# Guarding the shared PSUM bank of the row-pick and final-output matmuls in a hand-synchronised DLRM tower kernel

A Trainium2 kernel in raw Bass, reviewed for correctness before it was run.

## The reference

~~~python
import numpy as np
import jax
import jax.numpy as jnp
def _softmax(x, axis=-1):
    return jax.nn.softmax(x, axis=axis)
def _gelu(x):
    return jax.nn.gelu(x, approximate=True)
def _silu(x):
    return jax.nn.silu(x)
def _sigmoid(x):
    return jax.nn.sigmoid(x)
def _layernorm(x, axis=-1, eps=1e-05):
    m = jnp.mean(x, axis=axis, keepdims=True)
    v = jnp.var(x, axis=axis, keepdims=True)
    return (x - m) / jnp.sqrt(v + eps)
def _scatter_add(tgt, idx, src, axis=0):
    return tgt.at[idx].add(src)
def _segment_sum(src, seg, n):
    return jax.ops.segment_sum(src, seg, n)
kernel_name = 'mk_dlrm_tower_d1_rec_r8_b48892'
def setup_inputs(seed: int=0):
    np.random.seed(seed)
    _w = jnp.asarray
    def _rec_inputs():
        import jax
        import jax.numpy as jnp
        _tk = jax.random.key(seed)
        ids = jnp.stack([jax.random.randint(jax.random.fold_in(_tk, 200 + f), (2048,), 0, v, jnp.int32) for f, v in enumerate([1000, 1000, 12500, 1250, 12500, 1250, 125000, 1000, 1000, 1250, 1000, 1250, 1000, 1000, 1000, 1250, 1000, 1000, 12500, 12500, 1000, 12500, 1000, 12500, 1250, 12500])], axis=1)
        tbl_0 = 0.05 * jax.random.normal(jax.random.fold_in(_tk, 500 + 0), (1000, 128), jnp.float32)
        tbl_1 = 0.05 * jax.random.normal(jax.random.fold_in(_tk, 500 + 1), (1000, 128), jnp.float32)
        tbl_2 = 0.05 * jax.random.normal(jax.random.fold_in(_tk, 500 + 2), (12500, 128), jnp.float32)
        tbl_3 = 0.05 * jax.random.normal(jax.random.fold_in(_tk, 500 + 3), (1250, 128), jnp.float32)
        tbl_4 = 0.05 * jax.random.normal(jax.random.fold_in(_tk, 500 + 4), (12500, 128), jnp.float32)
        tbl_5 = 0.05 * jax.random.normal(jax.random.fold_in(_tk, 500 + 5), (1250, 128), jnp.float32)
        tbl_6 = 0.05 * jax.random.normal(jax.random.fold_in(_tk, 500 + 6), (125000, 128), jnp.float32)
        tbl_7 = 0.05 * jax.random.normal(jax.random.fold_in(_tk, 500 + 7), (1000, 128), jnp.float32)
        tbl_8 = 0.05 * jax.random.normal(jax.random.fold_in(_tk, 500 + 8), (1000, 128), jnp.float32)
        tbl_9 = 0.05 * jax.random.normal(jax.random.fold_in(_tk, 500 + 9), (1250, 128), jnp.float32)
        tbl_10 = 0.05 * jax.random.normal(jax.random.fold_in(_tk, 500 + 10), (1000, 128), jnp.float32)
        tbl_11 = 0.05 * jax.random.normal(jax.random.fold_in(_tk, 500 + 11), (1250, 128), jnp.float32)
        tbl_12 = 0.05 * jax.random.normal(jax.random.fold_in(_tk, 500 + 12), (1000, 128), jnp.float32)
        tbl_13 = 0.05 * jax.random.normal(jax.random.fold_in(_tk, 500 + 13), (1000, 128), jnp.float32)
        tbl_14 = 0.05 * jax.random.normal(jax.random.fold_in(_tk, 500 + 14), (1000, 128), jnp.float32)
        tbl_15 = 0.05 * jax.random.normal(jax.random.fold_in(_tk, 500 + 15), (1250, 128), jnp.float32)
        tbl_16 = 0.05 * jax.random.normal(jax.random.fold_in(_tk, 500 + 16), (1000, 128), jnp.float32)
        tbl_17 = 0.05 * jax.random.normal(jax.random.fold_in(_tk, 500 + 17), (1000, 128), jnp.float32)
        tbl_18 = 0.05 * jax.random.normal(jax.random.fold_in(_tk, 500 + 18), (12500, 128), jnp.float32)
        tbl_19 = 0.05 * jax.random.normal(jax.random.fold_in(_tk, 500 + 19), (12500, 128), jnp.float32)
        tbl_20 = 0.05 * jax.random.normal(jax.random.fold_in(_tk, 500 + 20), (1000, 128), jnp.float32)
        tbl_21 = 0.05 * jax.random.normal(jax.random.fold_in(_tk, 500 + 21), (12500, 128), jnp.float32)
        tbl_22 = 0.05 * jax.random.normal(jax.random.fold_in(_tk, 500 + 22), (1000, 128), jnp.float32)
        tbl_23 = 0.05 * jax.random.normal(jax.random.fold_in(_tk, 500 + 23), (12500, 128), jnp.float32)
        tbl_24 = 0.05 * jax.random.normal(jax.random.fold_in(_tk, 500 + 24), (1250, 128), jnp.float32)
        tbl_25 = 0.05 * jax.random.normal(jax.random.fold_in(_tk, 500 + 25), (12500, 128), jnp.float32)
        _rk = jax.random.fold_in(_tk, 7)
        r_dense_features = -0.000292821 + 1.00034 * jax.random.normal(jax.random.fold_in(_rk, 101), (2048, 128), jnp.float32)
        W_top1 = 0.0405887 * jax.random.normal(jax.random.fold_in(_tk, 801), (607, 512), jnp.float32)
        W_top2 = 0.0441942 * jax.random.normal(jax.random.fold_in(_tk, 802), (512, 256), jnp.float32)
        W_top3 = 0.0625 * jax.random.normal(jax.random.fold_in(_tk, 803), (256, 1), jnp.float32)
        b_top1 = jnp.zeros((512,), jnp.float32)
        b_top2 = jnp.zeros((256,), jnp.float32)
        return (r_dense_features, ids, tbl_0, tbl_1, tbl_2, tbl_3, tbl_4, tbl_5, tbl_6, tbl_7, tbl_8, tbl_9, tbl_10, tbl_11, tbl_12, tbl_13, tbl_14, tbl_15, tbl_16, tbl_17, tbl_18, tbl_19, tbl_20, tbl_21, tbl_22, tbl_23, tbl_24, tbl_25, W_top1, b_top1, W_top2, b_top2, W_top3)
    r_dense_features, ids, tbl_0, tbl_1, tbl_2, tbl_3, tbl_4, tbl_5, tbl_6, tbl_7, tbl_8, tbl_9, tbl_10, tbl_11, tbl_12, tbl_13, tbl_14, tbl_15, tbl_16, tbl_17, tbl_18, tbl_19, tbl_20, tbl_21, tbl_22, tbl_23, tbl_24, tbl_25, W_top1, b_top1, W_top2, b_top2, W_top3 = _rec_inputs()
    def _L0_rec_setup():
        import jax, jax.numpy as jnp
        import numpy as np
        F = 26
        _TRIU_I, _TRIU_J = np.triu_indices(F + 1, k=1)
        key = jax.random.key(seed)
        k1, k2 = jax.random.split(key)
        B, D = (4096, 128)
        dense_features = jax.random.normal(k1, (B, D), dtype=jnp.float32)
        sparse_features = jax.random.normal(k2, (B, F, D), dtype=jnp.float32)
        return {'dense_features': dense_features, 'sparse_features': sparse_features}
    _L0_rec_all = _L0_rec_setup()
    _L0_rec_in = {k: v for k, v in _L0_rec_all.items() if k in ()}
    del _L0_rec_all
    return {'r_dense_features': r_dense_features, 'ids': ids, 'tbl_0': tbl_0, 'tbl_1': tbl_1, 'tbl_2': tbl_2, 'tbl_3': tbl_3, 'tbl_4': tbl_4, 'tbl_5': tbl_5, 'tbl_6': tbl_6, 'tbl_7': tbl_7, 'tbl_8': tbl_8, 'tbl_9': tbl_9, 'tbl_10': tbl_10, 'tbl_11': tbl_11, 'tbl_12': tbl_12, 'tbl_13': tbl_13, 'tbl_14': tbl_14, 'tbl_15': tbl_15, 'tbl_16': tbl_16, 'tbl_17': tbl_17, 'tbl_18': tbl_18, 'tbl_19': tbl_19, 'tbl_20': tbl_20, 'tbl_21': tbl_21, 'tbl_22': tbl_22, 'tbl_23': tbl_23, 'tbl_24': tbl_24, 'tbl_25': tbl_25, 'W_top1': W_top1, 'b_top1': b_top1, 'W_top2': W_top2, 'b_top2': b_top2, 'W_top3': W_top3}
def reference(r_dense_features, ids, tbl_0, tbl_1, tbl_2, tbl_3, tbl_4, tbl_5, tbl_6, tbl_7, tbl_8, tbl_9, tbl_10, tbl_11, tbl_12, tbl_13, tbl_14, tbl_15, tbl_16, tbl_17, tbl_18, tbl_19, tbl_20, tbl_21, tbl_22, tbl_23, tbl_24, tbl_25, W_top1, b_top1, W_top2, b_top2, W_top3):
    import jax
    import jax.numpy as jnp
    def _L0_rec_ref(dense_features, sparse_features):
        import jax, jax.numpy as jnp
        import numpy as np
        F = 26
        _TRIU_I, _TRIU_J = np.triu_indices(F + 1, k=1)
        combined = jnp.concatenate([dense_features[:, None, :], sparse_features], axis=1)
        interactions = jnp.einsum('bfd,bgd->bfg', combined, combined)
        interactions_flat = interactions[:, _TRIU_I, _TRIU_J]
        return jnp.concatenate([dense_features, interactions_flat], axis=1)
    e = jnp.stack([tbl_0[ids[:, 0]], tbl_1[ids[:, 1]], tbl_2[ids[:, 2]], tbl_3[ids[:, 3]], tbl_4[ids[:, 4]], tbl_5[ids[:, 5]], tbl_6[ids[:, 6]], tbl_7[ids[:, 7]], tbl_8[ids[:, 8]], tbl_9[ids[:, 9]], tbl_10[ids[:, 10]], tbl_11[ids[:, 11]], tbl_12[ids[:, 12]], tbl_13[ids[:, 13]], tbl_14[ids[:, 14]], tbl_15[ids[:, 15]], tbl_16[ids[:, 16]], tbl_17[ids[:, 17]], tbl_18[ids[:, 18]], tbl_19[ids[:, 19]], tbl_20[ids[:, 20]], tbl_21[ids[:, 21]], tbl_22[ids[:, 22]], tbl_23[ids[:, 23]], tbl_24[ids[:, 24]], tbl_25[ids[:, 25]]], axis=1)
    z = _L0_rec_ref(r_dense_features, e)
    z = z.reshape(z.shape[0], -1)
    h = jnp.concatenate([z, r_dense_features], axis=1)
    h = jnp.maximum(h @ W_top1 + b_top1, 0.0)
    h = jnp.maximum(h @ W_top2 + b_top2, 0.0)
    y = h @ W_top3
    return y
_drawn_inputs = setup_inputs
def setup_inputs(seed=0):
    import zlib
    import numpy as np
    out = dict(_drawn_inputs(seed))
    spreads = {'b_top1': (0.0, 0.1), 'b_top2': (0.0, 0.1)}
    factors = {}
    for name, (base, spread) in spreads.items():
        noise = np.random.default_rng([zlib.crc32(name.encode()), seed]).standard_normal(out[name].shape)
        drawn = base * np.exp(spread * noise) if base else spread * noise
        out[name] = jnp.asarray(drawn.astype(out[name].dtype))
    for name, factor in factors.items():
        out[name] = (out[name] * factor).astype(out[name].dtype)
    return out
~~~

## The kernel before

This version failed with a data race:

~~~text
PsumBankConflict: PSUM bank conflict (core 0): PE WRITE(ps_pick_y) and the earlier DVE READ(ps_pick_y) both use PSUM bank 1, partitions 0-31, and nothing orders them: the earlier instruction is DVE instruction #186 and engine PE is only synchronized with DVE instructions through #185. Two engines may not access one 2048-byte PSUM bank within the same 32-partition quadrant at the same time, reads included and whether or not their bytes overlap (here partitions 0-127 on DVE and 0-127 on PE): the bank is one single-ported RAM per partition and the hardware does not arbitrate. On trn2 the NEFF runs to completion and NRT reports TRAINIUM_NC_ERROR_TYPE_PSUM_COLLISION (NRT_EXEC_COMPLETED_WITH_ERR, code 1004), a colliding read can return corrupted data and a colliding Activation or DVE write is mostly dropped; measured for every pairing of a PE write, an Activation read or write and a DVE read or write in one block, clean across quadrants and across banks. Order the two with a semaphore wait, or put them on different banks. (neuron-cc's scheduler fences such pairs, in a pass concourse does not run; Tile serializes the accesses to each PSUM bank.)
Prior Instruction I-2726 : DVE TensorCopy out=[dt.float32@y_all_set:R[DVE_tmp_2733][[16, 128], [1, 2]]] in=[dt.float32@ps_pick_y_set+256:[[512, 128], [1, 2]]]  update:S[s_y]++1
[cut]
~~~

~~~python
from contextlib import ExitStack
import concourse.bass as bass
from concourse import mybir
F32 = mybir.dt.float32
F16 = mybir.dt.float16
F32R = mybir.dt.float32r
I32 = mybir.dt.int32
ALU = mybir.AluOpType
ACT = mybir.ActivationFunctionType
P = 128
BATCH, D = 2048, 128
VOCAB = [1000, 1000, 12500, 1250, 12500, 1250, 125000, 1000, 1000, 1250, 1000, 1250, 1000,
         1000, 1000, 1250, 1000, 1000, 12500, 12500, 1000, 12500, 1000, 12500, 1250, 12500]
H1, H2 = 512, 256
SLOTS = len(VOCAB) + 1
COLS = SLOTS - 1
PAIRS = SLOTS * COLS // 2
PAIR_START = [c * COLS - c * (c - 1) // 2 for c in range(COLS)]
PICKED = [12, 13, 14, 16, 17, 22]
NX = len(PICKED)
ROWS = 1000
VP, VQ = 125, ROWS // 125
assert all(VOCAB[f] == ROWS for f in PICKED)
HI, LO = 0, 1
BATCHES = [(0, 1, 4), (4, 1, 4), (8, 1, 4), (12, 4, 2), (19, 1, 4), (24, 1, 3)]
NB = len(BATCHES)
HB = NB // 2
assert NB % 2 == 0
ARRIVING = [s + k * step for s, step, count in BATCHES for k in range(count)]
PLACE = [sum(x[2] for x in BATCHES[:b]) for b in range(NB)]
NG = len(ARRIVING) - 1
assert sorted(ARRIVING + [f + 1 for f in PICKED]) == list(range(SLOTS))
TILES = BATCH // P
TP = 2
PHASES = TILES // TP
NS = TP * P
RING = 4
ROUNDS = TILES // RING
assert RING == 2 * TP
GT = P // 4
GROUPS = TP * GT
PITCH = 32
KZ = PAIRS // 3
M1, M2 = H1 // P, H2 // P
PIECES = NX + 4
U_Z, U_ZT, U_H1, U_H2 = 0, 4, 6, 8
USES = 9
V, S = 0, 1
EMPTIER = [S, V, S, V, V, V, S, S, S]
CHUNKS = [range(0, 4), range(0), range(4, 6), range(6, 7), range(7, 8), range(8, 9)]
assert len(CHUNKS) == NX
FIRST_TILE = [range(0), range(0), range(0), range(0, 2), range(2, 4), range(4, 6)]
SECOND_TILE = [range(0, 2), range(2, 4), range(4, 5), range(5, 6), range(0)]
SECOND_AT_START = [range(0)] * 4 + [range(NB)]
assert len(FIRST_TILE) == NX
def even(batches):
    return [b for b in batches if b % 2 == 0]
def odd(batches):
    return [b for b in batches if b % 2 == 1]
def emptied(engine, uses):
    return sum(e == engine for e in EMPTIER[:uses])
def dlrm_tower(nc, dense, ids, tables, w1_in, b1_in, w2_in, b2_in, w3_in, out):
    with ExitStack() as ctx:
        def sb(name, shape, dt):
            return ctx.enter_context(nc.sbuf_tensor(name, shape, dt))
        def psum(name, shape):
            return ctx.enter_context(nc.psum_tensor(name, shape, F32))
        def sem(name):
            return ctx.enter_context(nc.semaphore(name))
        ident = sb("ident", [P, P], F32)
        ident16 = sb("ident16", [P, P], F16)
        vocab_i = sb("vocab_i", [P, VQ], I32)
        vocab_f = sb("vocab_f", [P, VQ], F32)
        ids_all = sb("ids_all", [P, TILES, len(VOCAB)], I32)
        ids16 = sb("ids16", [P, NX, TILES], F16)
        ids_phase = sb("ids_phase", [P, NX, TP], F16)
        ids_tile = sb("ids_tile", [P, RING, len(VOCAB)], I32)
        arrived = sb("arrived", [P, RING, NG + 1, D], F32)
        cols = sb("cols", [P, TP, P, PITCH], F32)
        pairs = sb("pairs", [GROUPS, 4, PAIRS], F32)
        ids_wide = sb("ids_wide", [P, 2, NS], F16)
        onehot = sb("onehot", [P, 2, VQ, NS], F32R)
        table = sb("table", [P, NX, 2, VQ * D], F32R)
        h1_full = sb("h1_full", [P, M1, NS], F32)
        h2 = sb("h2", [P, M2, NS], F32)
        w1 = sb("w1", [P, 2, 4, M1, P], F32R)
        w2 = sb("w2", [P, 2, M1, M2, P], F32R)
        with nc.sbuf_tensor("prod", [P, COLS, GROUPS], F32) as prod:
            pass
        h1 = sb("h1", [P, 2, M1, NS], F32R)
        with nc.sbuf_tensor("raw", [P, 2, VQ * D], F32) as raw:
            pass
        pairs_t = sb("pairs_t", [P, 2, 3, NS], F32R)
        dense_t = sb("dense_t", [P, 2, NS], F32R)
        w3 = sb("w3", [P, M2], F32)
        b1 = sb("b1", [P, M1], F32)
        b2 = sb("b2", [P, M2], F32)
        y_all = sb("y_all", [P, TILES], F32)
        ps_ids = psum("ps_ids", [P, NS])
        ps_pick_y = psum("ps_pick_y", [P, 2, NS])
        ps_pick, ps_y = ps_pick_y[:, 0, :], ps_pick_y[:, 1, 0:TP]
        ps_tr = psum("ps_tr", [P, 2, 4 * P])
        ps_prod = psum("ps_prod", [P, 4, 4, P])
        s_raw = [sem("s_raw0"), sem("s_raw1")]
        s_sum = sem("s_sum")
        s_hi = sem("s_hi")
        s_lo = sem("s_lo")
        s_ids = sem("s_ids")
        s_ids16 = sem("s_ids16")
        s_ident = sem("s_ident")
        s_ident0 = sem("s_ident0")
        s_const = sem("s_const")
        s_small = sem("s_small")
        s_zero = sem("s_zero")
        s_phase = sem("s_phase")
        s_idt = [sem(f"s_idt{k}") for k in range(RING)]
        s_dense = [sem(f"s_dense{k}") for k in range(RING)]
        s_rows = [sem(f"s_rows{k}") for k in range(RING)]
        s_wide_ps = sem("s_wide_ps")
        s_wide = sem("s_wide")
        s_onehot = sem("s_onehot")
        s_pick = sem("s_pick")
        s_picked = sem("s_picked")
        s_tr = sem("s_tr")
        s_cols = [sem("s_cols_v"), sem("s_cols_s")]
        s_prod_ps = sem("s_prod_ps")
        s_prod = [sem("s_prod_v"), sem("s_prod_s")]
        s_dense_hi = sem("s_dense_hi")
        s_dense_lo = sem("s_dense_lo")
        s_pairs_hi = sem("s_pairs_hi")
        s_h1_hi = sem("s_h1_hi")
        s_h1_lo = sem("s_h1_lo")
        s_tail_ps = sem("s_tail_ps")
        s_tail = [sem("s_tail_v"), sem("s_tail_s")]
        s_y_ps = sem("s_y_ps")
        s_y = sem("s_y")
        s_turn = sem("s_turn")
        s_turn_pe = sem("s_turn_pe")
        s_out = sem("s_out")
        ids_rows = ids.rearrange("(p t) f -> p t f", t=TILES)
        dense_rows = dense.rearrange("(p t) d -> p t d", t=TILES)
        def batch_columns(t, b):
            s0, step, count = BATCHES[b]
            return cols[:, t, :, s0:s0 + (count - 1) * step + 1:step].rearrange("d p s -> d s p")
        def empty_batch(engine, copy, me, n, t, b):
            count = BATCHES[b][2]
            engine.wait_ge(s_tr, (n * TP + t) * NB + b + 1)
            copy(batch_columns(t, b), ps_tr[:, b % 2, 0:count * P].rearrange("d (s p) -> d s p", s=count)
                 ).then_inc(s_cols[me], 1)
        def empty_products(copy, t, h, done):
            b = 2 * (h % 2)
            g = t * GT + 8 * h
            for j in range(4):
                at = slice(32 * j, 32 * j + 32)
                for_j = ps_prod[at, b:b + 2, :, j * COLS:(j + 1) * COLS].rearrange("r b g c -> r (b g) c")
                last = copy(prod[at, :, g:g + 8].rearrange("r c g -> r g c"), for_j)
            last.then_inc(done, 1)
        def empty_pairs(copy, u, done):
            for c in range(8 * u, min(8 * u + 8, COLS)):
                half = slice(GROUPS * (c % 2), GROUPS * (c % 2) + GROUPS)
                bank = ps_prod[half, u % 4, (c % 8) // 2].rearrange("g (j r) -> g j r", j=4)
                start, n = PAIR_START[c], COLS - c
                last = copy(pairs[:, :, start:start + n], bank[:, :, c + 1:SLOTS])
            last.then_inc(done, 1)
        def pair_rows(u):
            thirds = range(2) if u == U_ZT else range(2, 3)
            bank = ps_prod[0:KZ, u % 4].rearrange("k a b -> k (a b)")[:, 0:len(thirds) * NS]
            return thirds, bank.rearrange("k (z j g) -> k z j g", z=len(thirds), j=4)
        def pair_part(part, thirds):
            dst = pairs_t[0:KZ, part, thirds[0]:thirds[-1] + 1, :]
            return dst.rearrange("k z (g j) -> k z j g", j=4)
        def piece(i):
            buf = raw[:, i % 2, :]
            if i < NX:
                return buf[0:VP], table[0:VP, i, HI, :], table[0:VP, i, LO, :]
            if i < NX + 3:
                k0, count, rows = [(0, 1, P), (1, 2, KZ), (3, 1, KZ)][i - NX]
                src = buf[0:rows, 0:count * H1].rearrange("p (k j m) -> p k m j", k=count, m=M1)
                return src, w1[0:rows, HI, k0:k0 + count], w1[0:rows, LO, k0:k0 + count]
            src = buf.rearrange("p (k j m) -> p k m j", k=M1, m=M2)
            return src, w2[:, HI], w2[:, LO]
        block = ctx.enter_context(nc.Block())
        @block.sync
        def _(sp):
            sp.dma_start(ids_all[:], ids_rows).then_inc(s_ids, 16)
            def load_tile(r, k, first):
                if not first:
                    sp.wait_ge(s_rows[k], 16 * NG * r)
                sp.dma_start(ids_tile[:, k, :], ids_rows[:, bass.ds(r * RING + k, 1), :].rearrange("p a f -> p (a f)")
                             ).then_inc(s_idt[k], 16)
                if not first:
                    sp.wait_ge(s_tr, (r - 1) * RING * NB + (k + 1) * NB)
                sp.dma_start(arrived[:, k, 0, :], dense_rows[:, bass.ds(r * RING + k, 1), :].rearrange("p a d -> p (a d)")
                             ).then_inc(s_dense[k], 16)
            def load_piece(i):
                if i >= 2:
                    sp.wait_ge(s_lo, i - 1)
                buf = raw[:, i % 2, :]
                if i < NX:
                    sp.dma_start(buf[0:VP], tables[PICKED[i]].rearrange("(p q) d -> p (q d)", q=VQ)
                                 ).then_inc(s_raw[i % 2], 16)
                elif i == NX:
                    sp.dma_start(buf[:, 0:H1], w1_in[0:D, :]).then_inc(s_raw[i % 2], 16)
                    sp.dma_start(buf[:, H1:2 * H1], w1_in[D + PAIRS:, :]).then_inc(s_raw[i % 2], 16)
                elif i < NX + 3:
                    k0, count = [(0, 2), (2, 1)][i - NX - 1]
                    sp.dma_start(buf[0:KZ, 0:count * H1].rearrange("p (k h) -> p k h", k=count),
                                 w1_in[D + k0 * KZ:D + (k0 + count) * KZ, :].rearrange("(k p) h -> p k h", p=KZ)
                                 ).then_inc(s_raw[i % 2], 16)
                else:
                    sp.dma_start(buf, w2_in.rearrange("(p m) h -> p (m h)", m=M1)).then_inc(s_raw[i % 2], 16)
            load_tile(0, 0, True)
            load_piece(0)
            load_tile(0, 1, True)
            sp.dma_start(w3[:], w3_in.rearrange("(p m) o -> p (m o)", m=M2)).then_inc(s_small, 16)
            sp.dma_start(b1[:], b1_in.rearrange("(p m) -> p m", m=M1)).then_inc(s_small, 16)
            sp.dma_start(b2[:], b2_in.rearrange("(p m) -> p m", m=M2)).then_inc(s_small, 16)
            for i in range(1, PIECES):
                load_piece(i)
                if i < RING - 1:
                    load_tile(0, i + 1, True)
            with sp.Fori(1, ROUNDS) as r:
                for k in range(RING):
                    load_tile(r, k, False)
            sp.wait_ge(s_y, PHASES)
            sp.dma_start(out.rearrange("(p t) o -> p (t o)", t=TILES), y_all[:]).then_inc(s_out, 16)
            sp.wait_ge(s_out, 16)
        @block.gpsimd
        def _(pool):
            nc.gpsimd.memset(ident[:], 0.0).then_inc(s_ident0, 1)
            pool.wait_ge(s_ident0, 1)
            nc.gpsimd.affine_select(out=ident[:], in_=ident[:], compare_op=ALU.not_equal, fill=1.0, base=0,
                                    pattern=[[-1, P]], channel_multiplier=1).then_inc(s_ident, 1)
            nc.gpsimd.iota(vocab_i[:], pattern=[[1, VQ]], base=0, channel_multiplier=VQ).then_inc(s_ident, 1)
            def gather_tile(r, k, first):
                pool.wait_ge(s_idt[k], 16 * (r + 1))
                if not first:
                    pool.wait_ge(s_tr, (r - 1) * RING * NB + (k + 1) * NB)
                    pool.sem_inc(s_turn, 1)
                for a in range(1, NG + 1):
                    f = ARRIVING[a] - 1
                    pool.indirect_dma_start(arrived[:, k, a, :], None, tables[f],
                                            bass.IndirectOffsetOnAxis(ids_tile[:, k, f:f + 1], 0)
                                            ).then_inc(s_rows[k], 16)
            for k in range(RING):
                gather_tile(0, k, True)
            with pool.Fori(1, ROUNDS) as r:
                for k in range(RING):
                    gather_tile(r, k, False)
        @block.tensor
        def _(pe):
            def spread_ids(n, i):
                if i == 0:
                    pe.wait_ge(s_phase, n + 1)
                if not (isinstance(n, int) and n == 0 and i == 0):
                    pe.wait_ge(s_wide, n * NX + i)
                for t in range(TP):
                    last = nc.tensor.matmul(ps_ids[:, t * P:(t + 1) * P],
                                            ids_phase[:, i, t:t + 1].to_broadcast([P, P]), ident16[:],
                                            start=True, stop=True)
                last.then_inc(s_wide_ps, 1)
            def pick_rows(n, i, first):
                pe.wait_ge(s_onehot, (n * NX + i + 1) * VQ)
                if not (first and i == 0):
                    pe.wait_ge(s_picked, n * NX + i)
                if first:
                    pe.wait_ge(s_lo, i + 1)
                for q in range(VQ):
                    for part in (HI, LO):
                        last = nc.tensor.matmul(ps_pick, table[0:VP, i, part, q * D:(q + 1) * D],
                                                onehot[0:VP, i % 2, q, :],
                                                start=(q == 0 and part == 0), stop=(q == VQ - 1 and part == LO))
                last.then_inc(s_pick, 1)
            def transpose_batch(r, q, t, b):
                k = q * TP + t
                if b == 0:
                    pe.wait_ge(s_rows[k], 16 * NG * (r + 1))
                    pe.wait_ge(s_dense[k], 16 * (r + 1))
                if not (isinstance(r, int) and r == 0 and k == 0 and b < 2):
                    pe.wait_ge(s_cols[b % 2], (r * RING + k) * HB + b // 2)
                for s in range(BATCHES[b][2]):
                    last = nc.tensor.transpose(ps_tr[:, b % 2, s * P:(s + 1) * P],
                                               arrived[:, k, PLACE[b] + s, :], ident[:])
                last.then_inc(s_tr, 1)
            def multiply_tile(r, q, t, first):
                n = 2 * r + q
                for e in (V, S):
                    pe.wait_ge(s_cols[e], (n * TP + t + 1) * HB)
                if t == 0:
                    pe.wait_ge(s_picked, (n + 1) * NX)
                    if first:
                        pe.wait_ge(s_zero, 1)
                    else:
                        pe.wait_ge(s_tail[V], n * emptied(V, USES))
                        pe.wait_ge(s_tail[S], n * emptied(S, USES))
                for h in range(4):
                    if not (first and t == 0 and h < 2):
                        pe.wait_ge(s_prod[h % 2], (n * TP + t) * 2 + h // 2)
                    for g in range(8):
                        s = 4 * (8 * h + g)
                        dst = ps_prod[:, 2 * (h % 2) + g // 4, g % 4, 0:4 * COLS]
                        last = nc.tensor.matmul(dst, cols[:, t, s:s + 4, :].rearrange("d p s -> d (p s)"),
                                                cols[:, t, s:s + 4, 0:COLS], start=True, stop=True)
                    last.then_inc(s_prod_ps, 1)
                    if t == 0:
                        for b in (SECOND_AT_START if first else SECOND_TILE)[h + 1]:
                            transpose_batch(r, q, 1, b)
            def layer(dst, weights, inputs):
                parts = [(HI, HI), (HI, LO), (LO, HI)]
                for k, (w, x) in enumerate(zip(weights, inputs)):
                    for a, b in parts:
                        last = nc.tensor.matmul(dst, w[:, a], x[:, b], start=(k == 0 and (a, b) == parts[0]),
                                                stop=(k == len(inputs) - 1 and (a, b) == parts[-1]))
                return last
            def tail(n, chunk):
                base = [n * emptied(e, USES) for e in (V, S)]
                for u in CHUNKS[chunk]:
                    bank = ps_prod[:, u % 4].rearrange("p a b -> p (a b)")
                    if u >= 4:
                        e = EMPTIER[u - 4]
                        pe.wait_ge(s_tail[e], base[e] + emptied(e, u - 3))
                    if u == U_Z:
                        pe.wait_ge(s_prod[0], (n + 1) * TP * 2)
                        pe.wait_ge(s_prod[1], (n + 1) * TP * 2)
                    if u in (U_ZT, U_H1):
                        pe.wait_ge(s_tail[V], base[V] + emptied(V, u))
                        pe.wait_ge(s_tail[S], base[S] + emptied(S, u))
                    if U_ZT <= u < U_H1:
                        pe.sem_inc(s_turn_pe, 1)
                    if u == U_H1:
                        pe.wait_ge(s_dense_lo, n + 1)
                    if u == U_H2:
                        pe.wait_ge(s_h1_lo, (n + 1) * M1)
                    if u < U_ZT:
                        for c in range(8 * u, min(8 * u + 8, COLS), 2):
                            last = nc.tensor.transpose(ps_prod[:, u % 4, (c % 8) // 2, :],
                                                       prod[:, c:c + 2, :].rearrange("r c g -> r (c g)"), ident[:])
                    elif u < U_H1:
                        thirds, dst = pair_rows(u)
                        for z, k in enumerate(thirds):
                            for j in range(4):
                                last = nc.tensor.transpose(dst[:, z, j, :], pairs[:, j, k * KZ:(k + 1) * KZ],
                                                           ident[0:GROUPS, 0:GROUPS])
                    elif u < U_H2:
                        for z in range(2):
                            m = 2 * (u - U_H1) + z
                            last = layer(bank[:, z * NS:(z + 1) * NS],
                                         [w1[:, :, 0, m, :]] + [w1[0:KZ, :, k + 1, m, :] for k in range(3)],
                                         [dense_t[:]] + [pairs_t[0:KZ, :, k, :] for k in range(3)])
                    else:
                        for m in range(M2):
                            last = layer(bank[:, m * NS:(m + 1) * NS],
                                         [w2[:, :, k, m, :] for k in range(M1)], [h1[:, :, k, :] for k in range(M1)])
                    last.then_inc(s_tail_ps, 1)
            def third_layer(n):
                pe.wait_ge(s_tail[S], (n + 1) * emptied(S, USES))
                if not (isinstance(n, int) and n == 0):
                    pe.wait_ge(s_y, n)
                for t in range(TP):
                    for k in range(M2):
                        last = nc.tensor.matmul(ps_y[:, t:t + 1], h2[:, k, t * P:(t + 1) * P], w3[:, k:k + 1],
                                                start=(k == 0), stop=(k == M2 - 1))
                last.then_inc(s_y_ps, 1)
            def picks(r, q, first):
                n = 2 * r + q
                for i in range(NX):
                    if i + 2 < NX:
                        spread_ids(n, i + 2)
                    pick_rows(n, i, first)
                    if not first:
                        tail(n - 1, i)
                    for b in FIRST_TILE[i]:
                        transpose_batch(r, q, 0, b)
                for b in (SECOND_AT_START if first else SECOND_TILE)[0]:
                    transpose_batch(r, q, 1, b)
            def tiles(r, q, first, last):
                n = 2 * r + q
                for t in range(TP):
                    if not last:
                        spread_ids(n + 1, t)
                    multiply_tile(r, q, t, first)
                    if t == 0 and not first:
                        third_layer(n - 1)
            pe.wait_ge(s_const, 2)
            spread_ids(0, 0)
            spread_ids(0, 1)
            picks(0, 0, True)
            tiles(0, 0, True, False)
            pe.wait_ge(s_small, 16 * 3)
            pe.wait_ge(s_lo, PIECES)
            picks(0, 1, False)
            with pe.Fori(1, ROUNDS) as r:
                tiles(r - 1, 1, False, False)
                picks(r, 0, False)
                tiles(r, 0, False, False)
                picks(r, 1, False)
            tiles(ROUNDS - 1, 1, False, True)
            for chunk in range(len(CHUNKS)):
                tail(PHASES - 1, chunk)
            third_layer(PHASES - 1)
        @block.vector
        def _(dve):
            copy = nc.vector.tensor_copy
            def one_hot(n, i, first):
                for q in range(VQ):
                    if q == 0:
                        dve.wait_ge(s_wide, n * NX + i + 1)
                        if not (first and i < 2):
                            dve.wait_ge(s_pick, n * NX + i - 1)
                    nc.vector.tensor_scalar(onehot[0:VP, i % 2, q, :], ids_wide[0:VP, i % 2, :],
                                            vocab_f[0:VP, q:q + 1], None, ALU.is_equal).then_inc(s_onehot, 1)
            def split_piece(i):
                src, hi, lo = piece(i)
                if i == NX:
                    dve.wait_ge(s_raw[i % 2], 16 * (i // 2 + 2))
                    nc.vector.tensor_tensor(raw[:, i % 2, 0:H1], raw[:, i % 2, 0:H1], raw[:, i % 2, H1:2 * H1],
                                            ALU.add).then_inc(s_sum, 1)
                dve.wait_ge(s_hi, i + 1)
                nc.vector.tensor_tensor(lo, src, hi.bitcast(F32), ALU.subtract).then_inc(s_lo, 1)
            def empty_tail(n, chunk):
                for u in CHUNKS[chunk]:
                    bank = ps_prod[:, u % 4].rearrange("p g c -> p (g c)")
                    if U_H1 <= u < U_H2:
                        for m in range(2 * (u - U_H1), 2 * (u - U_H1) + 2):
                            dve.wait_ge(s_h1_hi, n * M1 + m + 1)
                            nc.vector.tensor_tensor(h1[:, LO, m, :], h1_full[:, m, :], h1[:, HI, m, :].bitcast(F32),
                                                    ALU.subtract).then_inc(s_h1_lo, 1)
                    if EMPTIER[u] != V:
                        continue
                    dve.wait_ge(s_tail_ps, n * USES + u + 1)
                    if u < U_ZT:
                        empty_pairs(copy, u, s_tail[V])
                    else:
                        thirds, src = pair_rows(u)
                        dve.wait_ge(s_pairs_hi, n * 2 + (u - U_ZT) + 1)
                        for z, k in enumerate(thirds):
                            last = nc.vector.tensor_tensor(pair_part(LO, [k])[:, 0], src[:, z],
                                                           pair_part(HI, [k])[:, 0].bitcast(F32), ALU.subtract)
                        last.then_inc(s_tail[V], 1)
            def empty_results(n):
                dve.wait_ge(s_y_ps, n + 1)
                copy(y_all[:, bass.ds(n * TP, TP)], ps_y).then_inc(s_y, 1)
            def stage_ids(n):
                if not (isinstance(n, int) and n == 0):
                    dve.wait_ge(s_wide_ps, n * NX)
                copy(ids_phase[:], ids16[:, :, bass.ds(n * TP, TP)]).then_inc(s_phase, 1)
            def picks(n, first):
                for i in range(NX):
                    if first and 0 < i < NX - 1:
                        split_piece(i + 1)
                    if not first and i > 0:
                        empty_tail(n - 1, i)
                    if i + 2 < NX:
                        one_hot(n, i + 2, first)
                    if not first and i == 0:
                        empty_tail(n - 1, i)
                    for b in even(FIRST_TILE[i]):
                        empty_batch(dve, copy, V, n, 0, b)
                if first:
                    for i in range(NX, PIECES):
                        split_piece(i)
                for b in even((SECOND_AT_START if first else SECOND_TILE)[0]):
                    empty_batch(dve, copy, V, n, 1, b)
            def tiles(n, first, last):
                second = SECOND_AT_START if first else SECOND_TILE
                if not last:
                    stage_ids(n + 1)
                for t in range(TP):
                    for h in (0, 2):
                        dve.wait_ge(s_prod_ps, n * TP * 4 + 4 * t + h + 1)
                        empty_products(copy, t, h, s_prod[0])
                        if t == 0:
                            for b in even(second[h + 1]) + even(second[h + 2]):
                                empty_batch(dve, copy, V, n, 1, b)
                        if not first and (t, h) == (1, 0):
                            empty_results(n - 1)
                        if not last and (t, h) in ((0, 2), (1, 0)):
                            one_hot(n + 1, t, False)
                dve.wait_ge(s_dense_hi, n + 1)
                nc.vector.tensor_tensor(dense_t[:, LO].rearrange("d (t p) -> d t p", t=TP), cols[:, :, :, 0],
                                        dense_t[:, HI].bitcast(F32).rearrange("d (t p) -> d t p", t=TP),
                                        ALU.subtract).then_inc(s_dense_lo, 1)
            dve.wait_ge(s_ident, 2)
            copy(ident16[:], ident[:]).then_inc(s_const, 1)
            nc.vector.memset(cols[:, :, :, SLOTS:PITCH], 0.0).then_inc(s_zero, 1)
            copy(vocab_f[:], vocab_i[:]).then_inc(s_const, 1)
            dve.wait_ge(s_ids, 16)
            for i, f in enumerate(PICKED):
                copy(ids16[:, i, :], ids_all[:, :, f]).then_inc(s_ids16, 1)
            dve.wait_ge(s_ids16, NX)
            dve.wait_ge(s_const, 2)
            dve.wait_ge(s_small, 16 * 3)
            stage_ids(0)
            split_piece(0)
            one_hot(0, 0, True)
            split_piece(1)
            one_hot(0, 1, True)
            picks(0, True)
            tiles(0, True, False)
            picks(1, False)
            with dve.Fori(2, PHASES) as n:
                tiles(n - 1, False, False)
                picks(n, False)
            tiles(PHASES - 1, False, True)
            for chunk in range(len(CHUNKS)):
                empty_tail(PHASES - 1, chunk)
            empty_results(PHASES - 1)
        @block.scalar
        def _(act):
            copy = nc.scalar.copy
            def widen(n, i, first):
                act.wait_ge(s_wide_ps, n * NX + i + 1)
                if not (first and i < 2):
                    act.wait_ge(s_onehot, (n * NX + i - 1) * VQ)
                copy(ids_wide[:, i % 2, :], ps_ids[:]).then_inc(s_wide, 1)
            def split_piece(i):
                src, hi, lo = piece(i)
                if i == NX:
                    act.wait_ge(s_sum, 1)
                else:
                    act.wait_ge(s_raw[i % 2], 16 * (i // 2 + 1 + (i > NX and (i - NX) % 2 == 0)))
                copy(hi, src).then_inc(s_hi, 1)
            def empty_tail(n, chunk):
                for u in CHUNKS[chunk]:
                    bank = ps_prod[:, u % 4].rearrange("p g c -> p (g c)")
                    if U_ZT <= u < U_H1:
                        thirds, src = pair_rows(u)
                        act.wait_ge(s_tail_ps, n * USES + u + 1)
                        for z, k in enumerate(thirds):
                            last = copy(pair_part(HI, [k])[:, 0], src[:, z])
                        last.then_inc(s_pairs_hi, 1)
                    if EMPTIER[u] != S:
                        continue
                    act.wait_ge(s_tail_ps, n * USES + u + 1)
                    if u < U_ZT:
                        empty_pairs(copy, u, s_tail[S])
                    elif u == U_H2:
                        for m in range(M2):
                            last = nc.scalar.activation(h2[:, m, :], bank[:, m * NS:(m + 1) * NS], ACT.Relu,
                                                        bias=b2[:, m:m + 1])
                        last.then_inc(s_tail[S], 1)
                    else:
                        tiles = range(2 * (u - U_H1), 2 * (u - U_H1) + 2)
                        for z, m in enumerate(tiles):
                            last = nc.scalar.activation(h1_full[:, m, :], bank[:, z * NS:(z + 1) * NS], ACT.Relu,
                                                        bias=b1[:, m:m + 1])
                        last.then_inc(s_tail[S], 1)
                        act.wait_ge(s_tail[S], n * emptied(S, USES) + emptied(S, u + 1))
                        for m in tiles:
                            copy(h1[:, HI, m, :], h1_full[:, m, :]).then_inc(s_h1_hi, 1)
            def picks(n, first):
                for i in range(NX):
                    if first and 0 < i < NX - 1:
                        split_piece(i + 1)
                    if i + 2 < NX:
                        widen(n, i + 2, first)
                    act.wait_ge(s_pick, n * NX + i + 1)
                    copy(cols[:, :, :, PICKED[i] + 1], ps_pick.rearrange("d (t p) -> d t p", t=TP)
                         ).then_inc(s_picked, 1)
                    if not first:
                        empty_tail(n - 1, i)
                    for b in odd(FIRST_TILE[i]):
                        empty_batch(act, copy, S, n, 0, b)
                if first:
                    for i in range(NX, PIECES):
                        split_piece(i)
                for b in odd((SECOND_AT_START if first else SECOND_TILE)[0]):
                    empty_batch(act, copy, S, n, 1, b)
            def tiles(n, first, last):
                second = SECOND_AT_START if first else SECOND_TILE
                for t in range(TP):
                    if not last:
                        widen(n + 1, t, False)
                    for h in range(4):
                        if h % 2:
                            act.wait_ge(s_prod_ps, n * TP * 4 + 4 * t + h + 1)
                            empty_products(copy, t, h, s_prod[1])
                        if t == 0:
                            for b in odd(second[h + 1]):
                                empty_batch(act, copy, S, n, 1, b)
                if first:
                    act.wait_ge(s_lo, PIECES)
                copy(dense_t[:, HI].rearrange("d (t p) -> d t p", t=TP), cols[:, :, :, 0]).then_inc(s_dense_hi, 1)
            act.wait_ge(s_small, 16 * 3)
            split_piece(0)
            widen(0, 0, True)
            split_piece(1)
            widen(0, 1, True)
            picks(0, True)
            tiles(0, True, False)
            picks(1, False)
            with act.Fori(2, PHASES) as n:
                tiles(n - 1, False, False)
                picks(n, False)
            tiles(PHASES - 1, False, True)
            for chunk in range(len(CHUNKS)):
                empty_tail(PHASES - 1, chunk)
def kernel(**inputs):
    import numpy as _np
    import concourse.bacc as _bacc
    from concourse import mybir as _mybir
    from concourse.bass_utils import run_bass_kernel_spmd as _run
    nc = _bacc.Bacc("TRN2", target_bir_lowering=False, num_devices=1)
    arrays, args = {}, {}
    names = ["r_dense_features", "ids"] + [f"tbl_{f}" for f in range(len(VOCAB))]
    for name in names + ["W_top1", "b_top1", "W_top2", "b_top2", "W_top3"]:
        a = _np.ascontiguousarray(inputs[name])
        arrays[f"in_{name}_dram"] = a
        args[name] = nc.dram_tensor(f"in_{name}_dram", a.shape, _mybir.dt.from_np(a.dtype), kind="ExternalInput").ap()
    out = nc.dram_tensor("out_0_dram", (BATCH, 1), F32, kind="ExternalOutput").ap()
    dlrm_tower(nc, args["r_dense_features"], args["ids"], [args[f"tbl_{f}"] for f in range(len(VOCAB))],
               args["W_top1"], args["b_top1"], args["W_top2"], args["b_top2"], args["W_top3"], out)
    r = _run(nc, [arrays], core_ids=[0])
    return r.results[0]["out_0_dram"]
~~~

## The change

The kernel runs a DLRM tower over eight phases of two 128-row tiles: it gathers embeddings, picks six small tables by one-hot matmul, forms pairwise products and runs a three-layer MLP. The picked rows and the final output column share one PSUM bank, `ps_pick_y`. The change makes the tensor engine wait, before a phase's first pick, until the vector engine has copied the earlier phase's output column out of that bank. The wait is left out of the first two phases, where no output has yet been written.

~~~diff
--- before.py
+++ after.py
@@ -264,8 +264,10 @@
                 if not (first and i == 0):
                     pe.wait_ge(s_picked, n * NX + i)
                 if first:
                     pe.wait_ge(s_lo, i + 1)
+                if i == 0 and not (isinstance(n, int) and n < 2):
+                    pe.wait_ge(s_y, n - 1)
                 for q in range(VQ):
                     for part in (HI, LO):
                         last = nc.tensor.matmul(ps_pick, table[0:VP, i, part, q * D:(q + 1) * D],
                                                 onehot[0:VP, i % 2, q, :],
~~~

## The check

The check is the build for the chip, then a run in the instruction-level simulator with its race detector on. The run must end, and the outputs must be finite and agree with the reference within bounds. The ways it can end:

A. it passes
B. a data race: two accesses to the same memory (SBUF, PSUM or DRAM) that nothing orders, a PSUM bank conflict among them
C. a semaphore race: a wait that different increments can meet, or an increment or clear that is not ordered with a wait and can change what the wait sees
D. deadlock or hang: instructions wait on each other for ever, whether the build finds the cycle, the simulator stops, or the run times out
E. NaN or inf turns up in an output or on the way
F. wrong values: finite, but they differ from the reference by more than the check allows
G. a read of memory that was never written or still holds another tile's data, or an access out of bounds
H. the build refuses the kernel: no space, an operand or instruction that the hardware rules do not allow, or a check of the builder such as low-precision accumulation
I. the chip stops the program with an error

## The review, before the run

**Bank 1 (`ps_pick_y`), the changed place.**
- PE writes `ps_pick` in `pick_rows` and `ps_y` in `third_layer`. ACT reads `ps_pick`; DVE reads `ps_y`.
- `third_layer(n-1)` runs inside `tiles(n)` after `multiply_tile(t=0)`. DVE reads its result in `empty_results(n-1)` at `(t, h) == (1, 0)` and raises `s_y` to n.
- PE's next write to the bank is `pick_rows(n+1, 0)`. The new `pe.wait_ge(s_y, n - 1)`, with n replaced by n+1, demands exactly n. For pick phase 2 it demands 1, met by `empty_results(0)`. For phase 7 it demands 6, met by `empty_results(5)`.
- Picks i = 1 to 5 follow in PE order.
- Phases 0 and 1 need no wait: `third_layer` first runs in `tiles(1)`.
- Inside the loop n is an expression, so the `isinstance` test fails and the wait is emitted.

**The other pairs on bank 1.**
- DVE's read of `ps_y` against ACT's next read of `ps_pick`: `s_y`, then the PE wait, then `s_pick`, then ACT. Ordered through PE.
- ACT's last `ps_pick` read against `third_layer`: `pe.wait_ge(s_picked, (n + 1) * NX)` in `multiply_tile`.
- `third_layer(m)` against the earlier `ps_y` read: `s_y >= m`.
- Last phase: `third_layer(7)` needs `s_y >= 7`, given by `empty_results(6)` in `tiles(7)`.
- Written bits: pick groups and output groups never interleave in the bank, so a `start` clears only finished groups.

**Deadlock from the new wait.**
- At `pick_rows(n, 0)` PE has already issued all of `tiles(n-1)`, including `third_layer(n-2)` and all products.
- DVE needs only those products, earlier transposes, `s_wide` for `one_hot(n, 0)` and `s_y_ps >= n-1` to reach `empty_results(n-2)`. None depends on the blocked pick.
- `one_hot(n, 0)`, also awaited by PE, precedes it in DVE order. No cycle.

**Other PSUM banks.**
- `ps_ids` (bank 0): `s_wide` holds PE back and `s_wide_ps` holds ACT.
- `ps_tr`: even batches belong to DVE and odd ones to ACT. The wait `(r * RING + k) * HB + b // 2` counts all earlier empties.
- `ps_prod`: each tail use u >= 4 waits for the emptier of u-4. The next `multiply_tile` waits for 4n on `s_tail[V]` and 5n on `s_tail[S]`, matching four V and five S entries in `EMPTIER`. ACT and DVE both read banks of u = 4 and 5, ordered by `s_pairs_hi`.

**SBUF reuse.**
- `prod` and `h1` overlap: `prod` is read by u < 4 before `h1` is written. PE reads `h1` at u = 8 before the next `s_prod_ps` releases writers.
- `raw` under `pairs_t` and `dense_t`: `s_lo` reaching `PIECES` closes it.
- `cols`: picks are written after `s_pick`, which follows the previous multiply. ACT's read of slot 0 is protected by `s_dense_hi`.
- `arrived` and `ids_tile`: overwritten only after `s_tr` and `s_rows` counts for the same ring slot. No two rounds add to one slot's semaphore together.
- `onehot`, `ids_wide`, `ids_phase`, `pairs`, `h1_full`, `h2`: each reuse waits on its last reader, directly or through PE.

**Loops.** PE runs r = 1..3 with two phases each; DVE and ACT run n = 2..7. All give picks 0..7 and tiles 0..7.

**Layouts and numerics.**
- `PAIR_START` matches the triu order. Column `4*g + j` is sample order.
- Both dense blocks of W1 are summed. The `(p m)` order agrees for b1, w2, b2 and w3.
- Ids below 1000 are exact in fp16. Hi/lo splits keep precision near fp32.
- Pads 27..31 of `cols` are zeroed and `s_zero` is awaited.

**Build.** Subtractions on loop expressions already serve as wait values (`tail(n - 1, i)`, `third_layer(n - 1)`).

**Least trust.** The steady-state loop body from phase 2 on, since the earlier run stopped at its first pick. It repeats phase 1's pattern with larger counts, and the count formulas hold.

Chances: A 92, B 3, C 1, D 1, E 0.5, F 1.5, G 0.3, H 0.5, I 0.2.

Forecast: A.

## The result

The version passed the check.

## Why

**What failed before.** The report names a PE write to `ps_pick_y` in bank 1 against DVE instruction #186, a copy into `y_all`. That copy is `empty_results`.

Counting DVE engine instructions from one in code order gives 28 before `picks(0, True)`, 44 in it, 37 in `tiles(0, True, False)` and 53 in `picks(1, False)`, so 162 before the loop. On the first trip, `tiles(1)` adds 1 for `stage_ids(2)`, 4 product copies, 2 batch copies, 4 product copies, 8 one-hot compares and 4 product copies. That makes 185, so `empty_results(0)` is #186.

Instruction #185 ends the third group of product copies. `multiply_tile` for t=1, h=2 waits for it: `s_prod[0]` must reach (1·2+1)·2+1 = 7. The PE write that fits is therefore `pick_rows(2, 0)`. Its one-hot wait covers only `one_hot(2, 0)`, which DVE runs before #186. Picks with i ≥ 1 were already covered, because `one_hot(2, 1)` follows `empty_results(0)` on DVE.

**What closes it.** The new line is `pe.wait_ge(s_y, n - 1)`.
- At n=2 it demands 1, which `empty_results(0)` gives.
- At n=7 it demands 6, which `empty_results(5)` gives inside `tiles(6)`.
- `third_layer(n - 2)` is the latest output group on PE before `pick_rows(n, 0)`, so n-1 copies are exactly all that have been asked for.
- Phases 0 and 1 follow no output group, so skipping the wait there loses nothing.

Only this edit separates the failing version from the passing one, so the two runs decide that this order was the missing one.

**Why it does not hang.** In code order, PE has issued all of `tiles(n - 1)`, including `third_layer(n - 2)`, before the new wait. The copy that raises `s_y` to n-1 sits in DVE's `tiles(n - 1)`. It needs counts of `s_wide_ps`, `s_prod_ps`, `s_tr`, `s_wide`, `s_pick` and `s_y_ps`, none of which depends on work that PE issues after the wait.

**Slips that would have broken it (not run).**
- `n - 2` would ask for one copy fewer (none at n=2), and the same conflict would remain.
- `n` would ask for a copy whose `third_layer(n - 1)` comes later on PE, in `tiles(n)`, so PE would wait for ever.

**The other pairs on bank 1.**
- ACT reads `ps_pick` only after `s_pick`, which now follows the DVE copy through PE.
- `pe.wait_ge(s_picked, (n + 1) * NX)` puts ACT's last read before `third_layer`.
- `pe.wait_ge(s_y, n)` in `third_layer` protects the previous output.
- Pick and output groups never overlap in time, so a `start` in the shared bank cannot clear the written bits of an open sum.

**Other risky places.**
- `ps_prod`: `EMPTIER` holds four V and five S entries, so `n * emptied(V, USES)` and its S twin ask for 4n and 5n before the next products.
- `prod` and `h1` share bytes. `prod` is last read at u=3, and `h1` is first written after `s_tail_ps` of u=6. PE reads `h1` at u=8, ahead of the products that allow the next `prod` write.
- `raw` is 8192 bytes per partition, equal to `pairs_t` (6144) plus `dense_t` (2048). `act.wait_ge(s_lo, PIECES)` precedes the first write there.

**Not settled.** The pass does not show the error margin against the reference, the time the new wait costs, or which of the other waits are spare.

## On a chip

No chip run is shown. The Trainium skill's page "PSUM — Partial Sum Buffer" says the hardware does not arbitrate bank accesses, so on silicon bank 1 depends on the same semaphore chain the simulator accepted. Speed on a chip, and whether the added PE wait leaves the array idle, rest on nothing shown.

## The review in hindsight

The forecast was right. The deciding step was counting the wait at both ends of the loop: "For pick phase 2 it demands 1, met by `empty_results(0)`. For phase 7 it demands 6, met by `empty_results(5)`." The second step was arguing that nothing DVE needs before that copy depends on the blocked pick, which rules out a new cycle; its list leaves out `s_wide_ps` and `s_pick`, whose counts also come from earlier PE work. It also checked ACT's read of the same bank, which the tool report, as far as it is printed, did not name.

One statement was given without its count: "the earlier run stopped at its first pick". It holds if the report numbers DVE engine instructions from one. The count gives 162 before the loop and 23 more up to the third group of product copies of `tiles(1)`, which makes `empty_results(0)` number 186. That count would also have shown why i = 0 was the only pick needing a guard: `one_hot(n, 1)` follows the copy on DVE and already orders the later picks.

## What to carry to other kernels

When two results share a PSUM bank, list every engine that touches the bank and order each pair, even where the bytes differ; the Trainium skill's PSUM page says to guard by bank and quadrant, not by address. When a wait is added to close such a gap, check its value on the first and last trip it covers. It must cover the other engine's newest access to the bank already requested, for example by naming it or a later compute instruction of that engine as `one_hot(n, 1)` is here, or through another engine that has waited for it, as ACT's wait on `s_pick` does through PE, and what it names must depend on nothing the waiter issues later. A report that gives the last synchronised instruction can, where its numbering matches a count of the code, be traced back to the place that lacks an order.
